# A change to a kernel

A Trainium2 kernel in raw Bass for eight cores. Each change is traced through the code before it is run; then its result is given, and at the end why.

## The inputs

The reference program's inputs, by name, type and shape, before any split over the cores:

~~~text
x: float32 [1, 16, 2048, 2048]
L0_conv_w: float32 [1, 16, 16]
L0_conv_qw1: float32 [1, 2048, 1, 2, 16]
L0_conv_qw2: float32 [1, 2048, 1, 2, 16]
L0_conv_kw1: float32 [1, 2048, 1, 2, 16]
L0_conv_kw2: float32 [1, 2048, 1, 2, 16]
L0_conv_qdd: float32 [1, 2048, 1, 16]
L0_conv_kdd: float32 [1, 2048, 1, 16]
L1_conv_qw1: float32 [1, 2048, 1, 2, 16]
L1_conv_qw2: float32 [1, 2048, 1, 2, 16]
L1_conv_kw1: float32 [1, 2048, 1, 2, 16]
L1_conv_kw2: float32 [1, 2048, 1, 2, 16]
L1_conv_qdd: float32 [1, 2048, 1, 16]
L1_conv_kdd: float32 [1, 2048, 1, 16]
L1_conv_w: float32 [1, 16, 16]
~~~

## The kernel

This version passes the check below. Lines that stand in the diff are not repeated here, as marked.

~~~python
# ... lines 1 to 3 stand in the diff
ALU = mybir.AluOpType
# ... lines 5 to 11 stand in the diff
TB = 128
SB = 2
# ... lines 14 to 355 stand in the diff
    from concourse.bass_utils import run_bass_kernel_spmd
    _, M, T, S = inputs["x"].shape
    E = P // M
    HALVES = T // E // TB
    STRIPS = S // CORES // SB
    arrays = [{} for _ in range(CORES)]
    nc = bacc.Bacc("TRN2", target_bir_lowering=False, num_devices=1)
    def dram(name, every):
        for core, a in enumerate(every):
            arrays[core][name] = a
        return nc.dram_tensor(name, every[0].shape, F32, kind="ExternalInput").ap()
    def layers(part):
        return np.stack([np.asarray(inputs[f"L{l}_conv_{part}"]) for l in range(LAYERS)]).squeeze()
    def own(a):
        return [np.ascontiguousarray(c) for c in a]
    xs = np.asarray(inputs["x"]).reshape(M, E, HALVES, BATCHES, MATS, CORES, STRIPS, SB)
    x = dram("x_tiles", own(xs.transpose(5, 6, 2, 3, 0, 1, 4, 7).reshape(CORES, STRIPS, HALVES, BATCHES, P, MATS, SB)))
    base = dram("base", [np.repeat(layers("w"), E, axis=1)] * CORES)
    def factors(kind):
        first = np.concatenate([layers(kind + "w1"), layers(kind + "dd")[:, :, None]], axis=2)
        second = layers(kind + "w2")
        first = first.transpose(3, 0, 1, 2)
        second = np.broadcast_to(second.reshape(1, *second.shape[:2], RANK * M), (*first.shape[:3], RANK * M))
        return np.concatenate([first, second], axis=3)
    q = factors("q").reshape(M, LAYERS, E, HALVES, PIECES, -1).transpose(1, 3, 4, 0, 2, 5)
    q_factors = dram("q_factors", [np.ascontiguousarray(q).reshape(LAYERS, HALVES, PIECES, P, -1)] * CORES)
    k = factors("k").reshape(M, LAYERS, CORES, STRIPS, PIECES, -1).transpose(2, 1, 3, 4, 0, 5)
    k_factors = dram("k_factors", own(np.repeat(k, E, axis=4)))
    out = nc.dram_tensor("out_tiles", x.shape, F32, kind="ExternalOutput").ap()
    build(nc, x, base, q_factors, k_factors, out)
    r = run_bass_kernel_spmd(nc, arrays, core_ids=list(range(CORES)))
    ys = np.stack([r.results[c]["out_tiles"] for c in range(CORES)])
    ys = ys.reshape(CORES, STRIPS, HALVES, BATCHES, M, E, MATS, SB).transpose(4, 5, 2, 3, 6, 0, 1, 7)
    return np.ascontiguousarray(ys).reshape(1, M, T, S)
~~~

## The check

Each version is built for the chip and then run in the instruction-level simulator with its race detector on. The run must end, and the outputs must be finite and agree with the reference within bounds. A version can fail by a data race, a semaphore race, a deadlock, NaN or inf, wrong values, a read of memory that it has not written, or a refusal by the build. The simulator fills memory that was never written with NaN and refuses most reads of bytes that still belong to an earlier tile.

## Change 1, to the kernel above

~~~diff
--- before.py
+++ after.py
@@ -1,3 +1,4 @@
+import itertools
 from contextlib import ExitStack
 import concourse.bass as bass
 from concourse import mybir
@@ -5,7 +6,9 @@
 ACT = mybir.ActivationFunctionType
 AX = mybir.AxisListType
 F32 = mybir.dt.float32
-P = 128
+P = 64
+FULL = 128
+SIDES = FULL // P
 LAYERS = 2
 RANK = 2
 CORES = 8
@@ -14,342 +17,506 @@
 MATS = TB
 BATCHES = TB // MATS
 PIECES = 1
-SIDE = 128
-PAIRS = SIDE // SB
+ROWS = TB
+HALF = ROWS // SIDES
+PAIRS = 32
+COLS = PAIRS * SB
 GROUP = 8
-GROUPS = SIDE // GROUP
+GROUPS = COLS // GROUP
 GROUP_PAIRS = GROUP // SB
-SLOTS = 4
-ROUND = GROUP * SLOTS
-ROUNDS = SIDE // ROUND
-RINGS = 2
-STAGES = 8
-AHEAD = STAGES - RINGS
+SLOTS = 3
+K_RING = 3
+LAG = 2
+PIECE = 16
 FIRSTS = RANK + 1
-DEPTH = 3
-WARMUPS = 9
-PARTS = 2
-PHASES = (("k", 0), ("q", 0), ("q", 1), ("k", 1))
+DEPTHS = {"dve": 4, "pool": 3}
+WARMUPS = 20
+AHEAD = 5
 def build(nc, x, base, q_factors, k_factors, out):
     STRIPS, HALVES = x.shape[:2]
     M = base.shape[2]
     FACTORS = FIRSTS + RANK * M
     E = P // M
-    BLOCKS = STRIPS // PAIRS
-    TILES = [(h, bl) for h in range(HALVES) for bl in range(BLOCKS)]
-    STEPS = [(tile, p, r) for tile in range(len(TILES)) for p in range(len(PHASES)) for r in range(ROUNDS)]
-    assert x.shape[2] == 1 and TB == SIDE
-    def table_of(step):
-        tile, p, r = STEPS[step]
-        kind, layer = PHASES[p]
-        return kind, layer, TILES[tile][kind == "k"], r
-    first_step = {}
-    for step in range(len(STEPS)):
-        first_step.setdefault(table_of(step), step)
-    fresh = [step for step in range(len(STEPS)) if first_step[table_of(step)] == step]
-    again = [step for step in range(len(STEPS)) if step not in fresh]
-    whole, early, late = range(ROUND), range(ROUND // 2), range(ROUND // 2, ROUND)
-    dve_steps = (1, 3)
-    items = {"dve": [(0, early)] + [(step, whole) for step in dve_steps]}
-    items["pool"] = [(0, late)] + [(step, whole) for step in fresh if step and step not in dve_steps]
+    SHARES = FULL // M
+    BANDS = HALVES // SIDES
+    ACROSS = STRIPS // PAIRS
+    BLOCKS = [(band, across) for band in range(BANDS) for across in range(ACROSS)]
+    N = len(BLOCKS)
+    BLOCK_SHARES = COLS // PIECE
+    assert x.shape[2] == 1 and GROUPS * GROUP == HALF and SIDES * GROUP == PIECE
+    SEQ = []
+    for n in range(N + 1):
+        for c in range(GROUPS):
+            SEQ += [("k0", n, c)] * (n < N) + [("k1", n - 1, c)] * (n > 0)
+        for g in range((GROUPS + LAG) * (n < N)):
+            SEQ += [("q0", n, g)] * (g < GROUPS) + [("q1", n, g - LAG)] * (g >= LAG)
+    AT = {group: i for i, group in enumerate(SEQ)}
+    LEAVES_BY = {"k0": "act", "q1": "act", "q0": "dve", "k1": "dve"}
+    LEFT = {b: {group: i for i, group in enumerate(g for g in SEQ if LEAVES_BY[g[0]] == b)} for b in ("act", "dve")}
+    LAYER = {"k0": 0, "q0": 0, "q1": 1, "k1": 1}
+    def chunk(kind, n, c):
+        return c if (n % 2 == 0) == (kind == "k0") else GROUPS - 1 - c
+    def in_order(n):
+        return [chunk("k0", n, c) for c in range(GROUPS)]
+    rows = lambda band, layer: [("rows", (band, layer, g)) for g in range(GROUPS)]
+    first_rows = rows(0, 0)
+    items = {
+        "dve": [("piece", (0, 0)), *first_rows[:5], ("piece", (1, 0)), *first_rows[5:]],
+        "pool": rows(0, 1) + [("piece", (0, 1)), ("piece", (1, 1))] + [
+            ("rows", (1, layer, g)) for g in range(GROUPS) for layer in range(LAYERS)],
+    }
+    KEPT = {(0, 1): 0, (1, 1): 1}
     with ExitStack() as ctx:
         def sb(name, shape):
             return ctx.enter_context(nc.sbuf_tensor(name, shape, F32))
         def sem(name):
             return ctx.enter_context(nc.semaphore(name))
-        tiles_sb = [sb(f"tile{h}", [P, PAIRS, SIDE, SB]) for h in range(2)]
-        ring = sb("ring", [P, RINGS, ROUND, M, E])
-        table = sb("table", [P, STAGES, ROUND, M])
-        ident = sb("ident", [P, P])
-        same_e = sb("same_e", [P, E])
-        same_m = sb("same_m", [P, M])
-        base_sb = sb("base_sb", [P, LAYERS, M])
-        warm = sb("warm", [P, 1])
-        factors = {b: sb(f"{b}_factors", [P, DEPTH, ROUND, FACTORS]) for b in items}
-        diags = {b: sb(f"{b}_diag", [P, ROUND, M]) for b in items}
-        tables = nc.dram_tensor("tables", [len(fresh), P, ROUND, M], F32).ap()
-        prod = ctx.enter_context(nc.psum_tensor("prod", [P, SLOTS, GROUP, P], F32))
+        x_tile = sb("x_tile", [FULL, 2, PAIRS, ROWS, SB])
+        y_tile = sb("y_tile", [FULL, PAIRS + GROUP_PAIRS, ROWS, SB])
+        q_mats = sb("q_mats", [FULL, LAYERS, GROUPS, SIDES, GROUP, M, E])
+        k_mats = sb("k_mats", [FULL, LAYERS, K_RING, GROUP, M, E])
+        q_table = sb("q_table", [FULL, LAYERS, GROUPS, PIECE, M])
+        k_table = sb("k_table", [FULL, LAYERS, COLS, M])
+        same_e = sb("same_e", [FULL, E])
+        same_m = sb("same_m", [FULL, M])
+        same_m_of_piece = sb("same_m_of_piece", [FULL, M])
+        base_sb = sb("base_sb", [FULL, LAYERS, M])
+        pool_factors = sb("pool_factors", [FULL, DEPTHS["pool"], PIECE, FACTORS])
+        pool_diag = sb("pool_diag", [FULL, PIECE, M])
+        columns = nc.dram_tensor("columns", [LAYERS, 2, M, SHARES, PIECE * M], F32).ap()
+        prod = ctx.enter_context(nc.psum_tensor("prod", [FULL, SLOTS, SIDES, GROUP * HALF], F32))
+        mask = ctx.enter_context(nc.psum_tensor("mask", [FULL, E], F32))
+        idle = ctx.enter_context(nc.psum_tensor("idle", [FULL, 2 * PIECE * M], F32))
+        LENT = GROUPS // 2
+        room = x_tile[:, 1, :LENT * GROUP_PAIRS, :, :].rearrange("p a t w -> p (a t w)")
+        sizes = [FULL, BLOCK_SHARES * FULL, 1, PIECE * M, 2 * PIECE * M] + [PIECE * FACTORS] * DEPTHS["dve"]
+        ends = list(itertools.accumulate(sizes))
+        ident, to_all, warm, dve_diag, pieces, *dve_factors = [room[:, end - size:end] for size, end in zip(sizes, ends)]
+        to_all = to_all.rearrange("p (s n) -> p s n", n=FULL)
+        pieces = pieces.rearrange("p (i r n) -> p i r n", i=2, n=M)
+        diags = {"dve": dve_diag.rearrange("p (r n) -> p r n", n=M), "pool": pool_diag[:, :, :]}
+        factors = {"dve": [f.rearrange("p (r f) -> p r f", f=FACTORS) for f in dve_factors],
+                   "pool": [pool_factors[:, i, :, :] for i in range(DEPTHS["pool"])]}
+        half_table = PIECE * M
+        lent_slot = prod[:, SLOTS - 1, 0, :]
+        sent_to = [idle[:, :half_table], idle[:, half_table:], lent_slot[:, :half_table], lent_slot[:, half_table:]]
         base_loaded = sem("base_loaded")
         x_loaded = [sem(f"x_loaded{c}") for c in range(GROUPS)]
         stored = [sem(f"stored{c}") for c in range(GROUPS)]
-        factors_loaded = {b: [sem(f"{b}_factors_loaded{i}") for i in range(DEPTH)] for b in items}
+        factors_loaded = {b: [sem(f"{b}_factors_loaded{i}") for i in range(DEPTHS[b])] for b in items}
         ident_zero = sem("ident_zero")
         ident_ready = sem("ident_ready")
         masks_ready = sem("masks_ready")
         base_ready = sem("base_ready")
         warmed = sem("warmed")
+        to_all_ready = sem("to_all_ready")
+        sent = sem("sent")
+        sent_copied = sem("sent_copied")
         multiplied_out = {b: sem(f"{b}_multiplied_out") for b in items}
         summed = {b: sem(f"{b}_summed") for b in items}
         built = {b: sem(f"{b}_built") for b in items}
-        saved = [sem(f"saved{i}") for i in range(STAGES)]
-        reloaded = [sem(f"reloaded{i}") for i in range(STAGES)]
-        filled = {b: [sem(f"{b}_filled{i}") for i in range(RINGS)] for b in ("dve", "act")}
-        first_filled = {b: sem(f"{b}_first_filled") for b in filled}
+        saved = {what: sem(f"saved{what[0]}{what[1]}") for what in ((0, 0), (1, 0), (0, 1), (1, 1))}
+        k_loaded = [sem(f"k_loaded{i}") for i in range(LAYERS)]
+        k_filled = [[sem(f"k{i}_filled{s}") for s in range(K_RING)] for i in range(LAYERS)]
+        q_filled = [sem(f"q_filled{i}") for i in range(LAYERS)]
         multiplied = sem("multiplied")
-        act_evac = sem("act_evac")
-        dve_evac = sem("dve_evac")
-        part_multiplied = sem("part_multiplied")
-        part_added = sem("part_added")
-        def group(tile, p, b):
-            return (tile * len(PHASES) + p) * GROUPS + b
-        def evacuated(tile, p, b):
-            return (act_evac, dve_evac)[p % 2], (tile * 2 + p // 2) * GROUPS + b + 1
-        own_es = {"dve": range(E // 2), "act": range(E // 2, E)}
-        def wait_filled(eng, step):
-            for b in ("dve", "act"):
-                eng.wait_ge(filled[b][step % RINGS], step // RINGS + 1)
-        def built_by(step, those):
-            b = "dve" if (step, those) in items["dve"] else "pool"
-            return built[b], items[b].index((step, those)) + 1
-        def slot_count(some, step):
-            return sum(s % STAGES == step % STAGES and s <= step for s in some)
-        def saved_by(step):
-            return saved[step % STAGES], slot_count(fresh, step) * 16
+        left = {b: sem(f"left_by_{b}") for b in ("act", "dve")}
+        def done(kind, n, g):
+            return multiplied, AT[kind, n, g] + 1
+        def evacuated(kind, n, g):
+            b = LEAVES_BY[kind]
+            return left[b], LEFT[b][kind, n, g] + 1
+        def built_by(kind, what):
+            b = next(b for b in items if (kind, what) in items[b])
+            return built[b], items[b].index((kind, what)) + 1
+        def factor_dmas(b, i):
+            kind, what = items[b][i]
+            return SHARES if kind == "piece" else (1, SIDES)[what[1]]
+        def factors_there(b, i):
+            slot = i % DEPTHS[b]
+            return factors_loaded[b][slot], sum(factor_dmas(b, o) for o in range(slot, i + 1, DEPTHS[b])) * 16
+        def load_factors(eng, b, i, shares=range(SHARES)):
+            kind, what = items[b][i]
+            if i >= DEPTHS[b]:
+                eng.wait_ge(built[b], i - DEPTHS[b] + 1)
+            there, loaded = factors[b][i % DEPTHS[b]], factors_loaded[b][i % DEPTHS[b]]
+            if kind == "piece":
+                layer, half = what
+                for share in shares:
+                    first = (half * SHARES + share) * PIECE // SB
+                    some = k_factors[layer, first:first + PIECE // SB, 0, :, :].rearrange("a (m e) f -> e m a f", e=E)
+                    eng.dma_start(there[share * M:(share + 1) * M, :, :].rearrange("p (a w) f -> p a (w f)", w=SB),
+                                  some[0]).then_inc(loaded, 16)
+                return
+            band, layer, g = what
+            some = q_factors[layer, band * SIDES:(band + 1) * SIDES, 0].rearrange("h p (b r) -> h p b r", b=SIDES)
+            some = some[:, :, :, g * GROUP * FACTORS:(g + 1) * GROUP * FACTORS]
+            if layer == 0:
+                eng.dma_start(there.rearrange("p (b r) f -> p b (r f)", b=SIDES), some.rearrange("h p b r -> (h p) b r")
+                              ).then_inc(loaded, 16)
+                return
+            for b in range(SIDES):
+                eng.dma_start(there[b * P:(b + 1) * P, :, :].rearrange("p (h r) f -> p h (r f)", h=SIDES),
+                              some[:, :, b, :].rearrange("h p r -> p h r")).then_inc(loaded, 16)
         def make(eng, b, i):
-            step, those = items[b][i]
-            kind, layer = table_of(step)[:2]
-            count = len(those)
-            sums = sum(2 if table_of(o)[0] == "q" else 1 for o, _ in items[b][:i])
-            entries, diag = table[:, step % STAGES, those.start:those.stop, :], diags[b][:, :count, :]
-            factor = factors[b][:, i % DEPTH, :count, :]
-            first = factor[:, :, :RANK].rearrange("p r (f o) -> p r f o", o=1).broadcast_to([P, count, RANK, M])
-            of_diag = factor[:, :, RANK:FIRSTS].broadcast_to([P, count, M])
+            kind, what = items[b][i]
+            sums = i + sum(o == "rows" for o, _ in items[b][:i])
+            diag, factor = diags[b], factors[b][i % DEPTHS[b]]
+            first = factor[:, :, :RANK].rearrange("p r (f o) -> p r f o", o=1).broadcast_to([FULL, PIECE, RANK, M])
+            of_diag = factor[:, :, RANK:FIRSTS].broadcast_to([FULL, PIECE, M])
             second = factor[:, :, FIRSTS:].rearrange("p r (f n) -> p r f n", f=RANK)
-            eng.wait_ge(factors_loaded[b][i % DEPTH], (i // DEPTH + 1) * 16)
+            same = same_m_of_piece if kind == "piece" else same_m
+            def all_rows(a):
+                return a.rearrange("p (o n) -> p o n", o=1).broadcast_to([FULL, PIECE, M])
+            eng.wait_ge(*factors_there(b, i))
             if i:
                 eng.wait_ge(built[b], i)
-            eng.tensor_tensor(diag, same_m[:, :].rearrange("p (o n) -> p o n", o=1).broadcast_to([P, count, M]),
-                              of_diag, ALU.mult).then_inc(multiplied_out[b], 1)
+            eng.tensor_tensor(diag, all_rows(same[:, :]), of_diag, ALU.mult).then_inc(multiplied_out[b], 1)
             eng.tensor_tensor(second, second, first, ALU.mult).then_inc(multiplied_out[b], 1)
-            if kind == "q":
+            if kind == "rows":
+                band, layer, g = what
+                entries = q_table[:, layer, g, :, :]
                 eng.wait_ge(base_ready, 1)
                 eng.wait_ge(multiplied_out[b], i * 2 + 1)
-                eng.tensor_tensor(diag, diag, base_sb[:, layer, :].rearrange("p (o n) -> p o n", o=1).broadcast_to(
-                    [P, count, M]), ALU.add).then_inc(summed[b], 1)
+                eng.tensor_tensor(diag, diag, all_rows(base_sb[:, layer, :]), ALU.add).then_inc(summed[b], 1)
                 sums += 1
-            if step >= STAGES:
-                wait_filled(eng, step - STAGES)
-                if step - STAGES in fresh:
-                    eng.wait_ge(*saved_by(step - STAGES))
+                if band:
+                    eng.wait_ge(q_filled[layer], g + 1)
+                    for piece, kept in KEPT.items():
+                        if (layer, g) == (0, kept):
+                            eng.wait_ge(saved[piece], 16)
+            elif what in KEPT:
+                entries = q_table[:, 0, KEPT[what], :, :]
+                eng.wait_ge(q_filled[0], KEPT[what] + 1)
+            else:
+                entries = pieces[:, what[0], :, :]
             eng.wait_ge(multiplied_out[b], i * 2 + 2)
             eng.tensor_tensor(entries, second[:, :, 0, :], second[:, :, 1, :], ALU.add).then_inc(summed[b], 1)
             eng.wait_ge(summed[b], sums + 1)
             eng.tensor_tensor(entries, entries, diag, ALU.add).then_inc(built[b], 1)
-        def ready_to_spread(eng, step, those):
-            if step >= RINGS:
-                tile, p, r = STEPS[step - RINGS]
-                eng.wait_ge(multiplied, group(tile, p, r * SLOTS + SLOTS - 1) + 1)
-            if step in fresh:
-                eng.wait_ge(*built_by(step, those))
+        def number(n, c):
+            return n * GROUPS + c
+        def k_filled_for(layer, n, c):
+            i = number(n, c)
+            return k_filled[layer][i % K_RING], i // K_RING + 1
+        def k_ready(eng, layer, n, c):
+            i = number(n, c)
+            if i >= K_RING:
+                eng.wait_ge(*done(("k0", "k1")[layer], *divmod(i - K_RING, GROUPS)))
+            if layer == 0 and n == 0:
+                eng.wait_ge(sent, BLOCK_SHARES)
+                if c >= GROUPS // 2:
+                    eng.wait_ge(sent_copied, 1)
             else:
-                eng.wait_ge(reloaded[step % STAGES], slot_count(again, step) * 16)
-        def to_spread(step, those, e):
-            return (ring[:, step % RINGS, those.start:those.stop, :, e],
-                    table[:, step % STAGES, those.start:those.stop, :])
-        def tile_of(tile, p, b):
-            kind, layer = PHASES[p]
-            buf = tiles_sb[(tile + 1 - layer) % 2]
-            if kind == "k":
-                return buf[:, b * GROUP_PAIRS:(b + 1) * GROUP_PAIRS, :, :]
-            return buf[:, :, b * GROUP:(b + 1) * GROUP, :]
-        def products(p, b):
-            v = prod[:, b % SLOTS, :, :]
-            if PHASES[p][0] == "k":
-                return v.rearrange("p (a w) t -> p a t w", w=SB)
-            return v.rearrange("p t (a w) -> p a t w", w=SB)
-        part_pairs = GROUP_PAIRS // PARTS
-        def in_parts(tile, p, b):
-            return group(tile, p, b) >= group(len(TILES), 0, 0) - SLOTS
-        def parts_of(b):
-            first = (b - (GROUPS - SLOTS)) * PARTS + 1
-            return [(first + i, slice(i * part_pairs, (i + 1) * part_pairs)) for i in range(PARTS)]
+                eng.wait_ge(k_loaded[layer], (n + layer) * SIDES * 16)
+        def k_source(layer, n, c):
+            at = chunk(("k0", "k1")[layer], n, c)
+            if layer == 0 and n == 0 and c < GROUPS // 2:
+                return idle[:, :].rearrange("p (r n) -> p r n", n=M)[:, at * GROUP:(at + 1) * GROUP, :]
+            return k_table[:, layer, at * GROUP:(at + 1) * GROUP, :]
+        def k_target(layer, n, c):
+            return k_mats[:, layer, number(n, c) % K_RING, :, :, :]
+        def q_ready(eng, band, layer, g):
+            eng.wait_ge(*built_by("rows", (band, layer, g)))
+            if band:
+                eng.wait_ge(*done(("q0", "q1")[layer], band * ACROSS - 1, g))
+        def q_target(layer, g):
+            return q_mats[:, layer, g, :, :, :, :].rearrange("p b r n e -> p (b r) n e")
+        def spread_all(eng, target, source, of_e, count):
+            shape = [FULL, count, M, E]
+            return eng.tensor_tensor(target, source.rearrange("p j (n o) -> p j n o", o=1).broadcast_to(shape),
+                                     of_e[:, :].rearrange("p (a b e) -> p a b e", a=1, b=1).broadcast_to(shape), ALU.mult)
+        def strips(of, n, at):
+            band, across = BLOCKS[n]
+            first = across * PAIRS + at * GROUP_PAIRS
+            return of[first:first + GROUP_PAIRS, band * SIDES:(band + 1) * SIDES, 0, :, :, :].rearrange(
+                "k h p t w -> (h p) k t w")
+        def x_chunk(n, at):
+            return x_tile[:, n % 2, at * GROUP_PAIRS:(at + 1) * GROUP_PAIRS, :, :]
+        def y_first(n):
+            return n % 2 * GROUP_PAIRS
+        def y_chunk(n, at):
+            first = y_first(n) + at * GROUP_PAIRS
+            return y_tile[:, first:first + GROUP_PAIRS, :, :]
+        def targets(kind, n, g):
+            slot = AT[kind, n, g] % SLOTS
+            if kind in ("k0", "k1"):
+                there = (y_chunk, x_chunk)[LAYER[kind]](n, chunk(kind, n, g))
+                return [(there, prod[:, slot, :, :].rearrange("p a (r k w) -> p k (a r) w", k=GROUP_PAIRS, w=SB))]
+            there = (y_tile[:, y_first(n):y_first(n) + PAIRS, :, :], x_tile[:, n % 2, :, :, :])[LAYER[kind]]
+            return [(there[:, :, a * HALF + g * GROUP:a * HALF + (g + 1) * GROUP, :],
+                     prod[:, slot, a, :].rearrange("p (r k w) -> p k r w", r=GROUP, w=SB)) for a in range(SIDES)]
         block = ctx.enter_context(nc.Block())
         @block.sync
         def _(sp):
-            def strips(of, tile, those):
-                h, bl = TILES[tile]
-                first = bl * PAIRS
-                return of[first + those.start:first + those.stop, h, 0, :, :, :].rearrange("a p t w -> p a t w")
-            def load_x(tile, c):
-                those = slice(c * GROUP_PAIRS, (c + 1) * GROUP_PAIRS)
-                sp.dma_start(tiles_sb[tile % 2][:, those, :, :], strips(x, tile, those)).then_inc(x_loaded[c], 16)
-            def store(tile, c):
-                first = c * GROUP_PAIRS
-                if not in_parts(tile, 3, c):
-                    sp.wait_ge(*evacuated(tile, 3, c))
-                    sp.dma_start(strips(out, tile, slice(first, first + GROUP_PAIRS)), tile_of(tile, 3, c)
-                                 ).then_inc(stored[c], 16)
-                    return
-                for n, part in parts_of(c):
-                    sp.wait_ge(part_added, n)
-                    sp.dma_start(strips(out, tile, slice(first + part.start, first + part.stop)),
-                                 tile_of(tile, 3, c)[:, part, :, :]).then_inc(stored[c], 16)
-            def load_factors(b, i):
-                step, those = items[b][i]
-                kind, layer, which, r = table_of(step)
-                if i >= DEPTH:
-                    sp.wait_ge(built[b], i - DEPTH + 1)
-                dst = factors[b][:, i % DEPTH, :len(those), :].rearrange("p r f -> p (r f)")
-                first = r * ROUND + those.start
-                if kind == "q":
-                    src = q_factors[layer, which, 0][:, first * FACTORS:(first + len(those)) * FACTORS]
-                else:
-                    first = (which * SIDE + first) // SB
-                    src = k_factors[layer, first:first + len(those) // SB, 0, :, :].rearrange("a p f -> p a f")
-                    dst = dst.rearrange("p (a f) -> p a f", f=SB * FACTORS)
-                sp.dma_start(dst, src).then_inc(factors_loaded[b][i % DEPTH], 16)
-            def save(step):
-                for those in (early, late) if step == 0 else (whole,):
-                    sp.wait_ge(*built_by(step, those))
-                sp.dma_start(tables[fresh.index(step)], table[:, step % STAGES, :, :]
-                             ).then_inc(saved[step % STAGES], 16)
-            def reload(step):
-                wait_filled(sp, step - STAGES)
-                if step - STAGES in fresh:
-                    sp.wait_ge(*saved_by(step - STAGES))
-                origin = first_step[table_of(step)]
-                sp.wait_ge(*saved_by(origin))
-                sp.dma_start(table[:, step % STAGES, :, :], tables[fresh.index(origin)]
-                             ).then_inc(reloaded[step % STAGES], 16)
-            load_factors("dve", 0)
-            load_factors("pool", 0)
+            def load_x(n, at):
+                if n >= 2:
+                    sp.wait_ge(stored[at], (n - 1) * 16)
+                elif n == 1 and at < LENT:
+                    sp.wait_ge(built["dve"], len(items["dve"]))
+                    sp.wait_ge(saved[0, 0], 16)
+                    sp.wait_ge(saved[1, 0], 16)
+                sp.dma_start(x_chunk(n, at), strips(x, n, at)).then_inc(x_loaded[at], 16)
+            def store(n, c):
+                at = chunk("k1", n, c)
+                sp.wait_ge(*evacuated("k1", n, c))
+                sp.dma_start(strips(out, n, at), x_chunk(n, at)).then_inc(stored[at], 16)
+            def save(what):
+                layer, half = what
+                sp.wait_ge(*built_by("piece", what))
+                source = q_table[:, 0, KEPT[what], :, :] if what in KEPT else pieces[:, layer, :, :]
+                sp.dma_start(columns[layer, half].rearrange("m s f -> s m f"), source.rearrange("p r n -> p (r n)")
+                             ).then_inc(saved[what], 16)
+            def load_columns(layer, n):
+                if n:
+                    for c in range(GROUPS - K_RING, GROUPS):
+                        sp.wait_ge(*k_filled_for(layer, n - 1, c))
+                half, part = divmod(BLOCKS[n][1], 2)
+                sp.wait_ge(saved[layer, half], 16)
+                some = columns[layer, half, :, part * BLOCK_SHARES:(part + 1) * BLOCK_SHARES, :].rearrange("m s f -> m (s f)")
+                for i in range(SIDES):
+                    sp.dma_start(k_table[i * P:(i + 1) * P, layer, :, :].rearrange("p r n -> p (r n)"),
+                                 some.rearrange("m (o f) -> m o f", o=1).broadcast_to([M, E, COLS * M])
+                                 ).then_inc(k_loaded[layer], 16)
+            load_factors(sp, "dve", 0, range(SHARES // 2))
             load_x(0, 0)
-            load_factors("dve", 1)
             load_x(0, 1)
-            load_factors("pool", 1)
+            load_factors(sp, "pool", 0)
+            for i in range(SIDES):
+                sp.dma_start(base_sb[i * P:(i + 1) * P, :, :], base.rearrange("l p n -> p l n")).then_inc(base_loaded, 16)
+            load_factors(sp, "dve", 1)
             load_x(0, 2)
-            sp.dma_start(base_sb[:, :, :], base.rearrange("l p n -> p l n")).then_inc(base_loaded, 16)
             load_x(0, 3)
-            load_factors("dve", 2)
-            load_x(0, 4)
-            load_factors("pool", 2)
-            for c in range(5, 9):
-                load_x(0, c)
-            load_factors("pool", 3)
-            for c in range(9, GROUPS):
-                load_x(0, c)
-            for step, (tile, p, r) in enumerate(STEPS):
-                if step in fresh:
-                    save(step)
-                later = step + AHEAD
-                if later in again:
-                    reload(later)
-                elif (later, whole) in items["pool"] and items["pool"].index((later, whole)) > DEPTH:
-                    load_factors("pool", items["pool"].index((later, whole)))
-                if p == 3:
-                    for c in range(r * SLOTS, (r + 1) * SLOTS):
-                        if tile + 1 < len(TILES):
-                            sp.wait_ge(multiplied, group(tile, p, c) + 1)
-                            load_x(tile + 1, c)
-                        store(tile, c)
+            load_factors(sp, "pool", 1)
+            load_factors(sp, "dve", 2)
+            for at in range(4, GROUPS):
+                sp.wait_ge(x_loaded[at - 4], 16)
+                load_x(0, at)
+                if at == 5:
+                    load_factors(sp, "dve", 3)
+                    load_factors(sp, "pool", 2)
+            save((0, 0))
+            for i in range(4, len(items["dve"])):
+                load_factors(sp, "dve", i)
+                load_factors(sp, "pool", i - 1)
+            load_columns(0, 1)
+            for at in in_order(1)[:GROUPS - LENT]:
+                load_x(1, at)
+            save((1, 0))
+            load_columns(1, 0)
+            for at in in_order(1)[GROUPS - LENT:]:
+                load_x(1, at)
+            next_factors = iter(range(len(items["dve"]) - 1, len(items["pool"])))
+            def more_factors(count):
+                for i in itertools.islice(next_factors, count):
+                    load_factors(sp, "pool", i)
+            more_factors(3)
+            for n in range(1, N + 1):
+                for c in range(GROUPS):
+                    store(n - 1, c)
+                    if n > 1 and c % 4 == 3:
+                        more_factors(1)
+                if n == 1:
+                    save((0, 1))
+                    save((1, 1))
+                if n + 1 < N:
+                    load_columns(0, n + 1)
+                if n < N:
+                    load_columns(1, n)
+                    for i, at in enumerate(in_order(n + 1) * (n + 1 < N)):
+                        load_x(n + 1, at)
+                        if i % 2:
+                            more_factors(1)
             for c in range(GROUPS):
-                sp.wait_ge(stored[c], (len(TILES) + (PARTS - 1) * in_parts(len(TILES) - 1, 3, c)) * 16)
+                sp.wait_ge(stored[c], N * 16)
         @block.gpsimd
         def _(pool):
+            def k_spread(n, c):
+                k_ready(pool, 0, n, c)
+                spread_all(pool, k_target(0, n, c), k_source(0, n, c), same_e, GROUP).then_inc(k_filled_for(0, n, c)[0], 1)
+            def q_spread(g):
+                q_ready(pool, 1, 1, g)
+                if g:
+                    pool.wait_ge(q_filled[1], GROUPS + g)
+                spread_all(pool, q_target(1, g), q_table[:, 1, g, :, :], same_e, PIECE).then_inc(q_filled[1], 1)
             pool.memset(ident[:, :], 0.0).then_inc(ident_zero, 1)
             pool.wait_ge(ident_zero, 1)
             pool.affine_select(out=ident[:, :], in_=ident[:, :], compare_op=ALU.not_equal, fill=1.0,
-                               base=0, pattern=[[-1, P]], channel_multiplier=1).then_inc(ident_ready, 1)
-            pool.wait_ge(masks_ready, 2)
-            for i in range(len(items["pool"])):
-                make(pool, "pool", i)
+                               base=0, pattern=[[-1, FULL]], channel_multiplier=1).then_inc(ident_ready, 1)
+            pool.wait_ge(masks_ready, 4)
+            next_item = iter(range(len(items["pool"])))
+            def build_more(count):
+                for i in itertools.islice(next_item, count):
+                    make(pool, "pool", i)
+            build_more(GROUPS)
+            for n in range(1, N):
+                k_spread(n, 0)
+                k_spread(n, 2)
+                if n == BANDS * ACROSS // 2:
+                    q_spread(1)
+                    q_spread(3)
+                build_more(1 if n == 1 else 2)
+                k_spread(n, 4)
+                k_spread(n, 6)
+                if n == BANDS * ACROSS // 2:
+                    for g in range(4, GROUPS):
+                        q_spread(g)
+                build_more(1 if n == 1 else 0)
+                build_more(4)
         @block.vector
         def _(dve):
-            def spread(step, those, es):
-                ready_to_spread(dve, step, those)
-                for e in es:
-                    dst, src = to_spread(step, those, e)
-                    last = dve.tensor_scalar(dst, src, same_e[:, e:e + 1], None, ALU.mult)
-                last.then_inc(first_filled["dve"] if those == early else filled["dve"][step % RINGS], 1)
-            def evacuate(tile, p, b):
-                there = tile_of(tile, p, b)
-                if in_parts(tile, p, b):
-                    for n, part in parts_of(b):
-                        dve.wait_ge(part_multiplied, n)
-                        dve.tensor_tensor(there[:, part, :, :], products(p, b)[:, part, :, :], there[:, part, :, :],
-                                          ALU.add).then_inc(part_added, 1)
-                    return
-                dve.wait_ge(multiplied, group(tile, p, b) + 1)
-                dve.tensor_tensor(there, products(p, b), there, ALU.add).then_inc(dve_evac, 1)
+            def k_spread(layer, n, c):
+                k_ready(dve, layer, n, c)
+                of_e = same_e if layer == 0 and c < GROUPS // 2 else mask
+                spread_all(dve, k_target(layer, n, c), k_source(layer, n, c), of_e, GROUP
+                           ).then_inc(k_filled_for(layer, n, c)[0], 1)
+            def q_spread(band, g):
+                q_ready(dve, band, 0, g)
+                spread_all(dve, q_target(0, g), q_table[:, 0, g, :, :], mask, PIECE).then_inc(q_filled[0], 1)
+            def add(kind, n, g):
+                if g == 0:
+                    dve.wait_ge(*evacuated({"q0": "k0", "k1": "q1"}[kind], n, GROUPS - 1))
+                dve.wait_ge(*done(kind, n, g))
+                for there, some in targets(kind, n, g):
+                    last = dve.tensor_tensor(there, some, there, ALU.add)
+                last.then_inc(left["dve"], 1)
             dve.wait_ge(ident_ready, 1)
-            dve.tensor_reduce(same_m[:, :], ident[:, :].rearrange("p (m e) -> p m e", e=E), AX.X, ALU.add
+            dve.tensor_reduce(same_m[:, :], ident[:, :].rearrange("p (i m e) -> p m i e", i=SIDES, e=E), AX.XY, ALU.add
                               ).then_inc(masks_ready, 1)
             dve.tensor_reduce(same_e[:, :], ident[:, :].rearrange("p (m e) -> p e m", e=E), AX.X, ALU.add
                               ).then_inc(masks_ready, 1)
-            dve.wait_ge(masks_ready, 2)
+            dve.tensor_reduce(mask[:, :], ident[:, :].rearrange("p (m e) -> p e m", e=E), AX.X, ALU.add
+                              ).then_inc(masks_ready, 1)
+            dve.tensor_reduce(same_m_of_piece[:, :], ident[:, :].rearrange("p (s m) -> p m s", m=M), AX.X, ALU.add
+                              ).then_inc(masks_ready, 1)
+            dve.wait_ge(masks_ready, 4)
+            for i in range(SIDES):
+                some = ident[:, :BLOCK_SHARES * M].rearrange("p (s m o) -> p s m o", m=M, o=1)
+                dve.tensor_copy(to_all[:, :, i * P:(i + 1) * P].rearrange("p s (m e) -> p s m e", e=E),
+                                some.broadcast_to([FULL, BLOCK_SHARES, M, E])).then_inc(to_all_ready, 1)
             make(dve, "dve", 0)
-            spread(0, early, own_es["dve"])
-            spread(0, late, own_es["dve"])
-            for step, (tile, p, r) in enumerate(STEPS):
-                if step + 1 in dve_steps:
-                    make(dve, "dve", dve_steps.index(step + 1) + 1)
-                if step + 1 < len(STEPS):
-                    spread(step + 1, whole, own_es["dve"])
-                if step == 0:
-                    dve.wait_ge(base_loaded, 16)
-                    dve.tensor_tensor(base_sb[:, :, :], base_sb[:, :, :],
-                                      same_m[:, :].rearrange("p (o n) -> p o n", o=1).broadcast_to([P, LAYERS, M]),
-                                      ALU.add).then_inc(base_ready, 1)
-                if p % 2:
-                    if r == 0:
-                        dve.wait_ge(*evacuated(tile, p - 1, GROUPS - 1))
-                    for s in range(SLOTS):
-                        evacuate(tile, p, r * SLOTS + s)
+            for c in range(K_RING):
+                k_spread(0, 0, c)
+            dve.wait_ge(base_loaded, SIDES * 16)
+            dve.tensor_tensor(base_sb[:, :, :], base_sb[:, :, :],
+                              same_m[:, :].rearrange("p (o n) -> p o n", o=1).broadcast_to([FULL, LAYERS, M]),
+                              ALU.add).then_inc(base_ready, 1)
+            make(dve, "dve", 1)
+            k_spread(0, 0, 3)
+            k_spread(0, 0, 4)
+            make(dve, "dve", 2)
+            k_spread(0, 0, 5)
+            k_spread(0, 0, 6)
+            q_spread(0, 0)
+            make(dve, "dve", 3)
+            k_spread(0, 0, 7)
+            q_spread(0, 1)
+            q_spread(0, 2)
+            for g in range(3, 5):
+                make(dve, "dve", g + 1)
+                q_spread(0, g)
+            for n in range(N + 1):
+                if n:
+                    for c in range(GROUPS):
+                        add("k1", n - 1, c)
+                        if c + K_RING < GROUPS:
+                            k_spread(1, n - 1, c + K_RING)
+                if n == N:
+                    break
+                for g in range(GROUPS):
+                    add("q0", n, g)
+                    if n == 0 and g < 4:
+                        make(dve, "dve", 6 + g)
+                        if g:
+                            q_spread(0, 4 + g)
+                    if n == ACROSS - 1:
+                        q_spread(1, g)
+                    if 4 < g:
+                        k_spread(1, n, g - 5)
         @block.scalar
         def _(act):
-            def spread(step, those, es):
-                ready_to_spread(act, step, those)
-                for e in es:
-                    dst, src = to_spread(step, those, e)
-                    last = act.activation(dst, src, ACT.Copy, scale=same_e[:, e:e + 1])
-                last.then_inc(first_filled["act"] if those == early else filled["act"][step % RINGS], 1)
-            def evacuate(tile, p, b):
-                if p == 0 and tile:
-                    act.wait_ge(stored[b], tile * 16)
-                act.wait_ge(multiplied, group(tile, p, b) + 1)
-                act.activation(tile_of(tile, p, b), products(p, b), ACT.Copy).then_inc(act_evac, 1)
-            act.wait_ge(masks_ready, 2)
+            def spread(target, source):
+                for e in range(E):
+                    last = act.activation(target[:, :, :, e], source, ACT.Copy, scale=same_e[:, e:e + 1])
+                return last
+            def k_spread(n, c):
+                k_ready(act, 0, n, c)
+                spread(k_target(0, n, c), k_source(0, n, c)).then_inc(k_filled_for(0, n, c)[0], 1)
+            def q_spread(band, g):
+                q_ready(act, band, 1, g)
+                if band:
+                    act.wait_ge(q_filled[1], band * GROUPS + g)
+                spread(q_target(1, g), q_table[:, 1, g, :, :]).then_inc(q_filled[1], 1)
+            def copy(kind, n, g):
+                act.wait_ge(*done(kind, n, g))
+                for there, some in targets(kind, n, g):
+                    last = act.activation(there, some, ACT.Copy)
+                last.then_inc(left["act"], 1)
+            load_factors(act, "dve", 0, range(SHARES // 2, SHARES))
+            act.wait_ge(masks_ready, 4)
             act.activation(warm[:, :], same_e[:, :1], ACT.Copy).then_inc(warmed, 1)
             act.wait_ge(warmed, 1)
-            spread(0, early, own_es["act"])
-            spread(0, late, own_es["act"])
-            for step, (tile, p, r) in enumerate(STEPS):
-                if step + 1 < len(STEPS):
-                    spread(step + 1, whole, own_es["act"])
-                if p % 2 == 0:
-                    for s in range(SLOTS):
-                        evacuate(tile, p, r * SLOTS + s)
+            act.wait_ge(sent, BLOCK_SHARES)
+            act.activation(k_table[:, 0, COLS // 2:, :].rearrange("p r n -> p (r n)"), lent_slot, ACT.Copy
+                           ).then_inc(sent_copied, 1)
+            for n in range(N):
+                for c in range(GROUPS):
+                    copy("k0", n, c)
+                    if n == 0 and c % 2:
+                        q_spread(0, c // 2)
+                    if n and c % 2 == 0 and c + K_RING < GROUPS:
+                        k_spread(n, c + K_RING)
+                for g in range(GROUPS):
+                    if n == 0 and g < 4:
+                        q_spread(0, 4 + g)
+                    copy("q1", n, g)
+                    if n == ACROSS - 1 and g in (0, 2):
+                        q_spread(1, g)
+                    if g == 6 and n + 1 < N:
+                        k_spread(n + 1, 1)
         @block.tensor
         def _(pe):
             pe.wait_ge(ident_ready, 1)
             for j in range(WARMUPS):
-                pe.matmul(prod[:, SLOTS - 1, j % GROUP, :], ident[:, :], ident[:, :], start=True, stop=True)
-            for step, (tile, p, r) in enumerate(STEPS):
-                kind, layer = PHASES[p]
-                src = tiles_sb[(tile + layer) % 2]
-                for s in range(SLOTS):
-                    b = r * SLOTS + s
-                    g = group(tile, p, b)
-                    if step == 0 and s == 0:
-                        pe.wait_ge(first_filled["dve"], 1)
-                        pe.wait_ge(first_filled["act"], 1)
-                    elif s == 0 or (step == 0 and s * GROUP == late.start):
-                        wait_filled(pe, step)
-                    if g >= SLOTS:
-                        pe.wait_ge(*evacuated(*divmod((g - SLOTS) // GROUPS, len(PHASES)), (g - SLOTS) % GROUPS))
-                    if p == 0:
-                        pe.wait_ge(x_loaded[b], tile * 16 + 16)
-                    if p == 2:
-                        pe.wait_ge(*evacuated(tile, 1, b))
-                    for j in range(GROUP):
-                        at = b * GROUP + j
-                        cols = src[:, at // SB, :, at % SB] if kind == "k" else src[:, :, at, :]
-                        last = pe.matmul(prod[:, s, j, :], ring[:, step % RINGS, s * GROUP + j, :, :].rearrange(
-                            "p n e -> p (n e)"), cols, start=True, stop=True)
-                        if in_parts(tile, p, b) and (j + 1) % (part_pairs * SB) == 0:
-                            last.then_inc(part_multiplied, 1)
-                    if not in_parts(tile, p, b):
-                        last.then_inc(multiplied, 1)
+                pe.matmul(idle[:, :FULL], ident[:, :], ident[:, :], start=True, stop=True)
+            pe.wait_ge(to_all_ready, SIDES)
+            pe.wait_ge(*built_by("piece", (0, 0)))
+            for share in range(BLOCK_SHARES):
+                pe.matmul(sent_to[share], to_all[:, share, :], pieces[:, 0, :, :].rearrange("p r n -> p (r n)"),
+                          start=True, stop=True).then_inc(sent, 1)
+            for i, (kind, n, g) in enumerate(SEQ):
+                layer, slot = LAYER[kind], i % SLOTS
+                if layer == 0:
+                    src = x_tile[:, n % 2, :, :, :]
+                else:
+                    src = y_tile[:, y_first(n):y_first(n) + PAIRS, :, :]
+                if kind in ("k0", "k1"):
+                    pe.wait_ge(*k_filled_for(layer, n, g))
+                else:
+                    pe.wait_ge(q_filled[layer], n // ACROSS * GROUPS + g + 1)
+                if kind == "k0":
+                    pe.wait_ge(x_loaded[chunk(kind, n, g)], (n + 1) * 16)
+                if kind == "q1":
+                    pe.wait_ge(*evacuated("q0", n, g))
+                if i >= SLOTS:
+                    pe.wait_ge(*evacuated(*SEQ[i - SLOTS]))
+                if i == SLOTS - 1:
+                    pe.wait_ge(sent_copied, 1)
+                for j in range(GROUP):
+                    for b in range(SIDES):
+                        for a in range(SIDES):
+                            tile = slice(a * P, (a + 1) * P)
+                            if kind in ("k0", "k1"):
+                                mat = k_mats[tile, layer, number(n, g) % K_RING, j, :, :]
+                                at = chunk(kind, n, g) * GROUP + j
+                                some = src[tile, at // SB, b * HALF:(b + 1) * HALF, at % SB]
+                                there = prod[b * P:(b + 1) * P, slot, a, :].rearrange("p (r j) -> p r j", j=GROUP)[:, :, j]
+                            else:
+                                mat = q_mats[tile, layer, g, b, j, :, :]
+                                some = src[tile, :, b * HALF + g * GROUP + j, :]
+                                there = prod[b * P:(b + 1) * P, slot, a, j * COLS:(j + 1) * COLS]
+                            last = pe.matmul(there, mat.rearrange("p n e -> p (n e)"), some, start=True, stop=True)
+                last.then_inc(multiplied, 1)
 def kernel(**inputs):
     import numpy as np
     import concourse.bacc as bacc
~~~

### Trace

1. The diff, hunk by hunk.
- Constants: P falls to 64, FULL is 128, SIDES 2. ROWS 128, HALF 64, PAIRS 32, COLS 64, GROUPS 8, SLOTS 3, K_RING 3, PIECE 16.
- Schedule: `SEQ` interleaves `k0` of block n with `k1` of n-1, then `q0` with `q1`.
- Buffers: `x_tile`, `y_tile`, `q_mats`, `k_mats`, the tables, `columns` in DRAM, PSUM `prod`, `mask` and `idle`. Views are carved from `room` in `x_tile` side 1.
- Semaphores: `sent`, `sent_copied`, `k_loaded`, `k_filled`, `q_filled`, `left`, `saved`.
- Helpers: `load_factors`, `make`, the spreads, `targets`.
- Queues: sync, gpsimd, vector, scalar and tensor are rewritten. PE uses 64x64 tiles.

2. Shapes. `part * BLOCK_SHARES` with two parts needs SHARES 8, so M=16, E=4 and FACTORS=35. Pieces cover 2*8*16=256 columns, so STRIPS=128 and ACROSS=4. The item lists name bands 0 and 1, so HALVES=4 and N=8. The assert holds: 8*8=64 and 2*8=16.

3. SBUF bytes per partition: x 65536, y 36864, q_mats 65536, k_mats 12288, q_table 16384, k_table 8192, small masks and base 16+64+64+128=272, pool_factors 3*16*35*4=6720, pool_diag 1024. The sum is 212816. The Trainium skill leaves about 208 KiB, so hardly anything remains. Rounding `same_e` up to 32 takes 16 more. It fits, tightly; any further builder reserve is not visible. `room` has 16*256=4096 floats and needs 128+512+1+256+512+4*560=3649.

4. PSUM. `prod` takes 3*2*2048=12288 bytes, six banks. `mask` and `idle` complete eight if each starts a bank; the printed lines do not show placement. Do two row tiles meet in one bank? The output is `prod[b * P:(b + 1) * P, slot, a, ...]` for row tile a, so bank follows a, and column tiles b use disjoint partitions. That satisfies the row-tile rule in the Trainium skill's PSUM page.

5. PSUM operands. `of_e = same_e if layer == 0 and c < GROUPS // 2 else mask`: the `idle` source pairs with SBUF `same_e`, and the `k_table` source pairs with PSUM `mask`. One PSUM input each. Pool uses only `same_e` and, for n>=1, `k_table`. All legal.

6. Borrowed slot. `lent_slot` is slot 2, bank 0. ACT copies it after `sent` 4; PE at i=2 has `pe.wait_ge(sent_copied, 1)`. DVE for c>=4 also waits `sent_copied`. Columns 32..63 hold shares 2 and 3, as `k_table[:, 0, COLS // 2:]` expects.

7. Layout. Layer 0 reads partition half h and writes partition half b (rows), with h in bank a. `y_tile` is thus swapped, and layer 1 swaps back. The factor load for layer 1 puts row half b on partitions `b * P` with `(h r)` inside, which matches `q_mats[tile, layer, g, b, j]`.

8. `y_tile` overlap. For n=0, k1(0,c) reads pairs 28-4c..31-4c; k0(1,c) writes 32-4c..35-4c, the chunk k1(0,c-1) finished with. PE order makes k1(0,c-1) finish before k0(1,c), and ACT waits the latter. For odd n, k1 reads 4+4c and the next k0 writes 4c: the same relation.

9. `x_tile` reuse. q1(g) overwrites rows that q0(g) read, issued at least two groups earlier, and matmuls complete in order. k1 adds wait for q1(n,7). `load_x(n>=2)` waits `stored[at]` at (n-1)*16. For n=1, at<4 waits built 10 plus both saves, so ident, to_all, factors and pieces are dead.

10. Fill rings. k0 at i waits done(i-3). Pool 0,2,4,6 and ACT 1,3,5,7 cover n>=1; i=8 (pool) and i=11 (ACT) share a semaphore, ordered through `done`. `q_filled[1]` band 1: ACT 0 and 2, pool 1,3,4..7, each waiting for 8+g. ACT at n=3,g=2 needs pool's g=1, which follows k_spread(4,2), needing done(3,7) and k_loaded 128. SP sends those columns after store(2,7). No cycle.

11. Factor supply. Pool builds 8, then 6 at each of n=1,2,3: 26 items, exactly the list. SP sends 9,10,11 (11 needs built 9, item 8, after k_spread(1,2), which needs done(0,7)). At n=1 it sends 12..15, needing up to built 13; pool reaches that once `save((0,1))` and `save((1,1))` land, both issued earlier. n=2 sends 16..21 and n=3 sends 22..25, each behind an item already supplied. DVE items 0..5 are built before its main loop, so SP's wait for built 6 at i=9 closes.

12. Kept pieces. Piece (0,1) overwrites `q_table[:,0,0]` after `q_filled[0]` reaches 1; rows (1,0,0) wait `saved[piece]`. The `columns` reader waits the matching `saved`. The DMA sides `[128,256]` against `[8,16,256]`, and `[64,1024]` against `[16,4,1024]`, have equal element counts in matching order; whether the builder insists on rank is not shown.

13. Does any DMA semaphore carry two transfers in flight? `load_x(1, 7)` follows `load_columns(0, 1)`, whose wait on `k_filled` for c=7 proves only done(0,4), so x_loaded[4]. `load_x(0, 7)`, 6 and 5 are not waited for directly, since SP waited only for chunks 0..3. If the first load were not known to have landed, PE's `x_loaded[7] >= 16` could count parts of the second load. The Trainium skill's DMA page warns of exactly this. Between the two loads, however, SP passes many waits (built 6, k fills, `saved`), so the early x load will have landed in a simulated schedule, and both issue from one queue. This stays open if the detector treats one queue's completions as unordered.

14. Other x_loaded reuse: chunks 0..3 of n=1 follow DVE's item 9, after add q0(0,3), hence all k0(0). Later loads follow store(n-1,7), and k0(n,7) precedes k1(n-1,7). Ordered.

15. Weighing. Arithmetic, rings, supply and lifetimes close. The open items are step 13's semaphore on chunks 5 to 7, the tight SBUF space, the PSUM placement of step 4 and DMA ranks. The riskiest new access is the shifted `y_tile` write, closed by PE completion order and `act.wait_ge(*done(kind, n, g))`. A pass is the likelier forecast, with a semaphore race as the main alternative.

Verdict before the run: it passes the check (chance of passing: 62 in 100).

### Result

The version passed the check. It also gave the right result on a Trainium2 chip.

## Why change 1 passed

A near version deadlocked:

~~~text
DeadlockException: Deadlock detected!
simulate(): machine quiescent with 48 timeline(s) still parked — deadlock:
  core 0 I-1080: parked on SemWait { wait: SyncWait { sync_type: semaphore, id: 118, ant_name: Some("dve_factors_loaded1"), wait_mode: sem_ge_imm, wait_value: Some(48), wait_reg: None }, receive_overhead_ns: 11 }
  core 0 I-130: parked on SemWait { wait: SyncWait { sync_type: semaphore, id: 136, ant_name: Some("dve_built"), wait_mode: sem_ge_imm, wait_value: Some(10), wait_reg: None }, receive_overhead_ns: 0 }
[cut]
~~~

From that version to this one:

~~~diff
--- before.py
+++ after.py
@@ -297,5 +297,5 @@
                     load_factors(sp, "pool", 2)
             save((0, 0))
-            for i in range(4, 9):
+            for i in range(4, len(items["dve"])):
                 load_factors(sp, "dve", i)
                 load_factors(sp, "pool", i - 1)
@@ -307,5 +307,5 @@
             for at in in_order(1)[GROUPS - LENT:]:
                 load_x(1, at)
-            next_factors = iter(range(8, len(items["pool"])))
+            next_factors = iter(range(len(items["dve"]) - 1, len(items["pool"])))
             def more_factors(count):
                 for i in itertools.islice(next_factors, count):
@@ -360,6 +360,6 @@
                 k_spread(n, 6)
                 if n == BANDS * ACROSS // 2:
-                    q_spread(5)
-                    q_spread(7)
+                    for g in range(4, GROUPS):
+                        q_spread(g)
                 build_more(1 if n == 1 else 0)
                 build_more(4)
@@ -471,5 +471,5 @@
                         q_spread(0, 4 + g)
                     copy("q1", n, g)
-                    if n == ACROSS - 1 and g % 2 == 0:
+                    if n == ACROSS - 1 and g in (0, 2):
                         q_spread(1, g)
                     if g == 6 and n + 1 < N:
~~~

The easiest place to break is the supply of the last DVE factor item. `items["dve"]` has 10 entries: a piece, five rows, a piece, three rows. `for i in range(4, len(items["dve"]))` therefore sends items 4 to 9.

Item 9 uses slot 9 % 4 = 1, after items 1 and 5. Each is a layer-0 rows item with one DMA, so `factors_there` asks for 3 * 16 = 48.

The near version stopped at `range(4, 9)`. Item 9 was never sent, so `dve_factors_loaded1` could not pass 32. That is the printed wait for 48, likely DVE in `make(dve, "dve", 9)`. The other printed wait, `dve_built` at 10, is likely sync in `load_x` with `sp.wait_ge(built["dve"], len(items["dve"]))`. Only item 9 brings that count to 10, so neither wait could end.

In this version the send of item 9 waits for built 9 - 4 + 1 = 6. DVE builds items 0 to 5 before its main loop, so the send gets through. It also stands in sync's program before the chunk loads that wait for 10.

The same loop now sends pool items 3 to 8, and `iter(range(len(items["dve"]) - 1, ...))` continues at 9, leaving no gap and no repeat. The deciding rule, that a wait needs enough issued increments, comes from the code and the message.

The trace in hindsight. The forecast was right. Step 11 decided it: item 9 is sent behind built 6, which DVE reaches early; step 9 names the wait for built 10.

Step 5 is false in "Pool uses only `same_e` and, for n>=1, `k_table`": Pool's `q_spread` also reads `q_table`, and its `make` reads `pool_factors`, `same_m`, `same_m_of_piece` and `base_sb`, all in SBUF.

The run settles that the build accepted the tight space of step 3, the PSUM placement of step 4 and the DMA ranks of step 12, all partly guessed. In step 13 the detector reported nothing about the second load on `x_loaded[7]`. One right run on the chip does not prove that overlap impossible.

To carry over. When a producer's loop over list items is re-bounded, count the items sent against the list length and compute the last item's slot count. Then check that its send stands before any wait in the same queue that needs that item finished.
